# A change to a kernel

A Trainium2 kernel in raw Bass for eight cores. Each change is traced through the code before it is run; then its result is given, and at the end why.

## The inputs

From the reference program:

~~~python
kernel_name = 'mk_sandwich_d1_jaxref_r8_811da1'
~~~

The reference program's inputs, by name, type and shape, before any split over the cores:

~~~text
L0_attn_x: float32 [4, 1024, 128]
L0_attn_w_attn: float32 [384, 128]
L0_attn_b_attn: float32 [384]
L0_attn_w_proj: float32 [128, 128]
L0_attn_b_proj: float32 [128]
L0_attn_w_assign: float32 [64, 128]
L0_ffn_ln1_g: float32 [128]
L0_ffn_ln1_b: float32 [128]
L0_ffn_w_qkv: float32 [128, 384]
L0_ffn_b_qkv: float32 [384]
L0_ffn_w_o: float32 [128, 128]
L0_ffn_b_o: float32 [128]
L0_ffn_ln2_g: float32 [128]
L0_ffn_ln2_b: float32 [128]
L0_ffn_gate_w: float32 [128, 8]
L0_ffn_gate_b: float32 [8]
L0_ffn_W1: float32 [8, 128, 512]
L0_ffn_b1: float32 [8, 512]
L0_ffn_W2: float32 [8, 512, 128]
L0_ffn_b2: float32 [8, 128]
~~~

## The kernel

This version passes the check below. Parts that the changes do not touch are left out, as marked.

~~~python
import struct
from typing import Callable
from dataclasses import dataclass
import concourse.bass as bass
from concourse import mybir
from contextlib import ExitStack
P = 128
B, T, C = 4, 1024, 128
CORES = 8
OWN = B * T // CORES
H, D = 16, 8
HG, J = 4, 4
NT, NOWN = T // P, OWN // P
NCL, GS = 64, 32
NTPC = T // NCL
NCPG = GS // NTPC
NG = T // GS
E, DFF = 8, 512
FC = DFF // P
TK = T + NCL
PARTS = 3
PAIRS = [(1, 3), (1, 2), (1, 1), (2, 1), (3, 1), (2, 2)]
ROWS = len(PAIRS) * D
KROWS = ROWS + PARTS
MASKS = 64
MAX0, MAX1 = MASKS + ROWS, MASKS + KROWS
NOCT = P // NTPC
KSPAN = (NG // 2 - 1) * NCPG + GS
TABS = 8 + GS + 2 * KSPAN + NCL + NOCT
HW = 32
SCALE = float(D) ** -0.5
EPS = 1e-5
NEG = -1e30
TWO_ONES = struct.unpack("f", struct.pack("I", 0x3F803F80))[0]
fp32 = mybir.dt.float32
bf16 = mybir.dt.bfloat16
ALU = mybir.AluOpType
ACT = mybir.ActivationFunctionType
AX = mybir.AxisListType
LN_AND_EXP = 6
def over(ap, n, axis=1):
    a = ap.unsqueeze(axis)
    s = list(a.shape)
    s[axis] = n
    return a.broadcast_to(s)
class Chain:
    def __init__(self, eng, sem, n=0):
        self.eng, self.sem, self.n = eng, sem, n
    def __call__(self, ins):
        self.n += 1
        ins.then_inc(self.sem, 1)
        self.eng.wait_ge(self.sem, self.n)
class Buffers:
    pass
def program(nc, A, out):
    ctx = ExitStack()
    v = Buffers()
    with ctx:
        def sb(name, shape, dt=fp32):
            return ctx.enter_context(nc.sbuf_tensor(name, shape, dt))
        v.sem = lambda name: ctx.enter_context(nc.semaphore(name))
        dram = lambda name, shape: nc.dram_tensor(name, shape, bf16, kind="Internal").ap()
# ... lines 63 to 66 left out
        v.ps = ctx.enter_context(nc.psum_tensor("ps", [P, 8, 512], fp32))
# ... lines 68 to 71 left out
        v.hT = sb("hT", [P, T])
        v.Qst = sb("Qst", [P, 2, HG, J, 512], bf16)
        v.Kst = sb("Kst", [P, HG, J, TK], bf16)
        v.K2 = v.Qst[:, 0, :, :, :].rearrange("p g j n -> p g (j n)").rearrange("p g (j n) -> p g j n", j=2)
        v.Q2 = sb("Q2", [P, HG, 2 * OWN], bf16)
        v.Vst = sb("Vst", [P, NT, H, HW])
        v.Vcl = sb("Vcl", [P, H // 2, 2 * HW])
        work = sb("work", [P, 2 * (T + TK) + PARTS * (T + TK) // 2])
        place = [0]
        def carve(n):
            place[0] += n
            return work[:, place[0] - n:place[0]]
        v.QF, v.QR, v.KF, v.KR = (carve(w) for w in (T, T, TK, TK))
        v.Qp = carve(PARTS * T // 2).bitcast(bf16).rearrange("p (a n) -> p a n", a=PARTS)
        v.Kp = carve(PARTS * TK // 2).bitcast(bf16).rearrange("p (a n) -> p a n", a=PARTS)
        place[0] = 0
        v.ring = [carve(512) for _ in range(8)]
        v.Osb = [carve(512) for _ in range(2)]
        v.rec = carve(4 * J)
        v.hid = v.ring
        v.w1, v.w2 = sb("w1", [P, 3 * C]), sb("w2", [P, 3 * C])
        v.wp, v.wo = sb("wp", [P, C]), sb("wo", [P, C])
        v.bprow, v.borow = sb("bprow", [P, C]), sb("borow", [P, C])
        weights = v.Kst.rearrange("p g j n -> p (g j n)")[:, 0:2 * 2 * E * DFF].bitcast(fp32)
        v.W1 = weights[:, 0:E * DFF].rearrange("p (e f) -> p e f", e=E)
        v.W2 = weights[:, E * DFF:2 * E * DFF].rearrange("p (e f c) -> p e f c", e=E, f=FC)
        v.QF2, v.QR2, v.KF2, v.KR2 = (sb(n, [P, 512]) for n in ("QF2", "QR2", "KF2", "KR2"))
        v.Qp2, v.Kp2 = (sb(n, [P, PARTS, 512], bf16) for n in ("Qp2", "Kp2"))
        v.b1T = sb("b1T", [P, E, FC])
        v.b2b = sb("b2b", [P, E, C])
        v.gw, v.gbrow, v.iota = sb("gw", [P, E]), sb("gbrow", [P, E]), sb("iota", [P, E])
        tabs = sb("tabs", [P, TABS])
        place[0] = 0
        def table(n):
            place[0] += n
            return tabs[:, place[0] - n:place[0]]
        v.tabs = tabs
        v.cols, v.qtab, v.ktab, v.ctab, v.ind = (table(n) for n in (8, GS, 2 * KSPAN, NCL, NOCT))
        (v.BQ1, v.BK1, v.BQ2, v.BK2, v.G1, v.B1, v.G2, v.B2) = range(8)
        v.bvrow = sb("bvrow", [P, 2, C])
        v.eps, v.eps2 = sb("eps", [P, 1]), sb("eps2", [P, 1])
        v.load_tables = lambda act: act.add_instruction(mybir.InstLoadActFuncSet(
            name=nc.get_next_instruction_name(), act_func_set_id=LN_AND_EXP, ins=[], outs=[]))
        v.stat, v.mv = sb("stat", [P, NT, 6]), sb("mv", [P, NT, 2])
        v.small, v.shift1 = sb("small", [P, 10, NT]), sb("shift1", [P, NT])
        v.lg, v.wt = sb("lg", [P, NT]), sb("wt", [P, NT])
        v.sm, v.wT, v.sm2 = sb("sm", [NT, P]), sb("wT", [NT, P]), sb("sm2", [NT, 2, E])
        v.fill = sb("fill", [P, 512], bf16)
        v.Aw, v.cxT = sb("Aw", [P, NCL]), sb("cxT", [P, P])
        v.Mneg, v.Mres = ([sb(f"{n}{i}", [P, J * 4]) for i in range(2)] for n in ("Mneg", "Mres"))
        v.Mhalf = sb("Mhalf", [P, 2, HG, J * 4])
        v.Mpart = [sb(f"Mpart{i}", [P, PARTS * J * 4], bf16) for i in range(2)]
        v.MT = [sb(f"MT{i}", [PARTS * J * 4, P], bf16) for i in range(2)]
        v.was = sb("was", [P, NT, C])
        v.Y = v.was
        v.GL, v.red = sb("GL", [P, 6, NOWN, E]), sb("red", [P, 7, NOWN])
        v.EW = sb("EW", [P, NOWN, E])
        v.late = v.sem("late_loaded")
        v.experts_in = v.sem("experts_loaded")
        v.mask_loaded, v.maxima_set = v.sem("masks_loaded"), v.sem("maxima_rows_loaded")
        v.masked0, v.masked = v.sem("first_masks_copied"), v.sem("masks_copied")
        v.q_stored, v.k_stored = ([v.sem(f"{n}_parts_half{h}_stored") for h in range(2)] for n in "qk")
        v.c_stored, v.c_loaded = v.sem("cluster_parts_stored"), v.sem("cluster_parts_loaded")
        v.stacked1 = [[v.sem(f"stack1_{h}_{g}_loaded") for g in range(HG if h == 0 else 1)] for h in range(2)]
        v.parts_ready = {(n, a): v.sem(f"{n}_part{a}_ready") for n in "qk" for a in range(PARTS)}
        v.kc_ready = v.sem("cluster_parts_ready")
        v.stored_q2, v.stored_k2 = v.sem("query_parts2_stored"), [v.sem(f"key_parts2_half{h}_stored") for h in range(2)]
        v.rows2_set = v.sem("stage2_maxima_rows_set")
        v.stacked2 = [[v.sem(f"stack2_{h}_{g}_loaded") for g in range(HG)] for h in range(2)]
        names = {n: v.sem(f"p2_{n}") for n in Prepare2.NAMES}
        first, second = (Prepare2(v, n, names) for n in range(2))
        stages = [prepare1(A, v), attend1(A, v, first), attend2(A, v, first, second), route(v), experts(v, out)]
        with nc.Block() as block:
            @block.sync
            def _(sp):
                for stage in stages:
                    stage.sync(sp)
            @block.scalar
            def _(act):
                for stage in stages:
                    stage.scalar(act)
            @block.gpsimd
            def _(pool):
                for stage in stages:
                    stage.gpsimd(pool)
            @block.vector
            def _(dve):
                for stage in stages:
                    stage.vector(dve)
            @block.tensor
            def _(pe):
                for stage in stages:
                    stage.tensor(pe)
@dataclass
class Stage:
    sync: Callable
    scalar: Callable
    gpsimd: Callable
    vector: Callable
    tensor: Callable
def nothing(eng):
    pass
def row_stats(dve, chain, v, src, n):
    for t in range(n):
        last = dve.bn_stats(v.stat[:, t, :], src(t))
    chain(last)
    for t in range(n):
        last = dve.bn_aggr(v.mv[:, t, :], v.stat[:, t, :])
    return last
def bank(v, i, n=2):
    return v.ps[:, i:i + n, :].rearrange("p a n -> p (a n)")
def keep_busy(pe, v, i, n):
    for _ in range(n):
        pe.matmul(v.ps[:, i, :], v.fill[:, 0:P], v.fill[:, :], start=True, stop=True)
def sliding(ap, at, n, step, width):
    a = ap[:, at:at + width]
    return bass.AP(a.tensor, a.offset, [a.ap[0], [step, n], [1, width]])
def inverse_root(act, logged, n, log, out, variance, eps, scale=1.0):
    act.activation(log, variance, ACT.Ln, bias=eps[:, 0:1], scale=scale).then_inc(logged, 1)
    act.wait_ge(logged, n)
    return act.activation(out, log, ACT.Exp, scale=-0.5)
def prepare1(A, v):
    S = {n: v.sem(f"p1_{n}") for n in (
# ... lines 195 to 197 left out
    qm, km = A["c_qrows"].bitcast(bf16), A["c_krows"].bitcast(bf16)
    cols = lambda n: slice(n * 512, n * 512 + 512)
    KC = v.KF[:, T:TK]
    ready = v.parts_ready
# ... lines 202 to 210 left out
        sp.dma_start(v.tabs[:, :], A["c_tabs"]).then_inc(S["tabs"], 16)
        sp.dma_start(v.Qst[0:MASKS, 0, 0, 0, :], qm[:, cols(0)]).then_inc(v.mask_loaded, 16)
        sp.dma_start(v.Kst[0:MASKS, 0, 0, :], km).then_inc(v.mask_loaded, 16)
        sp.dma_start(v.Qst[MAX0:MAX1].rearrange("p h g j n -> p (h g j n)"), A["c_zeros"].bitcast(bf16))          .then_inc(v.maxima_set, 16)
        sp.dma_start(v.Kst[MAX0:MAX1].rearrange("p g j n -> p (g j n)"), A["c_ones"].bitcast(bf16)).then_inc(v.maxima_set, 16)
        sp.dma_start(v.bvrow[:, 0, :], A["b_v1"].partition_broadcast(P)).then_inc(S["bv"], 16)
        store(sp, 0)
    def store(eng, n):
        for a in range(PARTS):
            eng.wait_ge(ready["q", a], n + 1)
            store_part(eng, v.q1_dram[n], 0, a, v.Qp[:, a, cols(n)]).then_inc(v.q_stored[n], 16)
            eng.wait_ge(ready["k", a], n + 1)
            store_part(eng, v.k1_dram[n], 1, a, v.Kp[:, a, cols(n)]).then_inc(v.k_stored[n], 16)
    def copy_query_masks(act, g):
        first = 0 if g else 1
        act.activation(v.Qst[0:MASKS, 0, g, first:J], over(v.Qst[0:MASKS, 0, 0, 0, :], J - first), ACT.Copy)
    def copy_key_masks(act, g):
        first = 0 if g else 1
        act.activation(v.Kst[0:MASKS, g, first:J].bitcast(fp32), over(v.Kst[0:MASKS, 0, 0, :].bitcast(fp32), J - first),
                       ACT.Copy).then_inc(v.masked0, 1)
    def scalar(act):
        v.load_tables(act)
        for n in range(2):
            act.wait_ge(S["aggr"], n + 1)
            inverse_root(act, S["log"], n + 1, v.small[:, 0, n * 4:n * 4 + 4], v.small[:, 1, n * 4:n * 4 + 4],
                         v.mv[:, n * 4:n * 4 + 4, 1], v.eps).then_inc(S["root"], 1)
            act.wait_ge(S["turned"], n + 1)
            act.activation(v.hT[:, cols(n)], v.ps[:, n, :], ACT.Copy).then_inc(S["hT"], 1)
            if n == 0:
                act.dma_start(v.Qst[0:MASKS, 1].rearrange("p g j n -> p (g j) n"), over(qm[:, cols(1)], H)).then_inc(v.masked, 16)
        act.wait_ge(v.mask_loaded, 32)
        copy_query_masks(act, 0)
        for n in range(2):
            act.wait_ge(S["qf"], n + 1)
            act.activation(v.Qp[:, 0, cols(n)], v.QF[:, cols(n)], ACT.Copy).then_inc(ready["q", 0], 1)
            act.wait_ge(S["kf"], n + 1)
            act.activation(v.Kp[:, 0, cols(n)], v.KF[:, cols(n)], ACT.Copy).then_inc(ready["k", 0], 1)
            if n == 0:
                act.wait_ge(S["shifted"], 1)
                act.activation(v.wT[:, :], v.sm[:, :], ACT.Exp).then_inc(S["ex"], 1)
                copy_key_masks(act, 0)
            else:
                act.wait_ge(S["cx_ps"], 1)
                act.activation(v.cxT[:, :].rearrange("p (a c) -> p a c", a=2), over(v.ps[:, 1, 0:NCL], 2), ACT.Copy)\
                   .then_inc(S["cx"], 1)
            act.wait_ge(S["qr"], n + 1)
            act.activation(v.Qp[:, 1, cols(n)], v.QR[:, cols(n)], ACT.Copy).then_inc(ready["q", 1], 1)
            act.wait_ge(S["kr"], n + 1)
            act.activation(v.Kp[:, 1, cols(n)], v.KR[:, cols(n)], ACT.Copy).then_inc(ready["k", 1], 1)
        for a in range(PARTS):
            act.wait_ge(v.kc_ready, a + 1)
            store_part(act, v.c1_dram, 1, a, v.Kp[:, a, T:TK]).then_inc(v.c_stored, 16)
        copy_query_masks(act, 1)
        copy_key_masks(act, 1)
        store(act, 1)
        for g in (2, 3):
            copy_query_masks(act, g)
            copy_key_masks(act, g)
        act.wait_ge(v.q_stored[1], 16 * PARTS)
        load_queries(act, v, 1, slice(0, HG))
        act.wait_ge(v.k_stored[1], 16 * PARTS)
        load_keys(act, v, 1, slice(0, HG))
    def gpsimd(pool):
        chain = Chain(pool, S["const"])
        chain(pool.memset(v.Vst[:, :, :, D:HW], 0.0))
        chain(pool.memset(v.Vcl[:, :, :], 0.0))
        chain(pool.memset(v.Vst[:, :, :, D:D + 1], 1.0))
        chain(pool.memset(v.Vcl[0:64, :, D:D + 1], 1.0))
        chain(pool.memset(v.Vcl[64:P, :, HW + D:HW + D + 1], 1.0))
        pool.wait_ge(S["values"], 1)
    def vector(dve):
        chain = Chain(dve, S["chain"])
        dve.memset(v.fill[:, :], 1.0).then_inc(S["fill"], 1)
        dve.memset(v.eps[:, :], EPS)
        dve.memset(v.eps2[:, :], EPS * EPS)
        for n in range(2):
            half = range(n * 4, n * 4 + 4)
            dve.wait_ge(S[f"x{n}"], 16)
            for t in half:
                last = dve.bn_stats(v.stat[:, t, :], v.X[:, t, :])
            chain(last)
            for t in half:
                last = dve.bn_aggr(v.mv[:, t, :], v.stat[:, t, :])
            last.then_inc(S["aggr"], 1)
            dve.wait_ge(S["root"], n + 1)
            for t in half:
                dve.tensor_scalar(v.XN[:, t, :], v.X[:, t, :], v.mv[:, t, 0:1], v.small[:, 1, t:t + 1],
                                  ALU.subtract, ALU.mult).then_inc(S["norm"], 1)
        dve.wait_ge(S["was"], 16)
        dve.wait_ge(S["norm"], NT)
        chain(dve.tensor_tensor(v.was[:, :, :], v.was[:, :, :], v.XN[:, :, :], ALU.mult))
        dve.tensor_reduce(v.lg[:, :], v.was[:, :, :], AX.X, ALU.add).then_inc(S["lg"], 1)
        def value_q(n):
            dve.wait_ge(S["q_ps"], n + 1)
            dve.scalar_tensor_tensor(grouped(v.QF[:, cols(n)]), grouped(v.ps[:, 2 + n, :]), v.cols[:, v.BQ1:v.BQ1 + 1],
                                     over(v.qtab, NG // 2), ALU.add, ALU.mult).then_inc(S["qf"], 1)
        def value_k(n):
            dve.wait_ge(S["k_ps"], n + 1)
            dve.scalar_tensor_tensor(grouped(v.KF[:, cols(n)]), grouped(v.ps[:, 4 + n, :]), v.cols[:, v.BK1:v.BK1 + 1],
                                     sliding(v.ktab, n * KSPAN, NG // 2, NCPG, GS), ALU.add, ALU.mult).then_inc(S["kf"], 1)
        def rest_q(n):
            dve.wait_ge(ready["q", 0], n + 1)
            dve.wait_ge(S["qf"], n + 1)
            dve.tensor_tensor(v.QR[:, cols(n)], v.QF[:, cols(n)], v.Qp[:, 0, cols(n)], ALU.subtract).then_inc(S["qr"], 1)
        def rest_k(n):
            dve.wait_ge(ready["k", 0], n + 1)
            dve.wait_ge(S["kf"], n + 1)
            dve.tensor_tensor(v.KR[:, cols(n)], v.KF[:, cols(n)], v.Kp[:, 0, cols(n)], ALU.subtract).then_inc(S["kr"], 1)
        def last_q(n):
            dve.wait_ge(ready["q", 1], n + 1)
            dve.wait_ge(S["qr"], n + 1)
            dve.tensor_tensor(v.Qp[:, 2, cols(n)], v.QR[:, cols(n)], v.Qp[:, 1, cols(n)], ALU.subtract)\
               .then_inc(ready["q", 2], 1)
        def last_k(n):
            dve.wait_ge(ready["k", 1], n + 1)
            dve.wait_ge(S["kr"], n + 1)
            dve.tensor_tensor(v.Kp[:, 2, cols(n)], v.KR[:, cols(n)], v.Kp[:, 1, cols(n)], ALU.subtract)\
               .then_inc(ready["k", 2], 1)
        dve.wait_ge(S["tabs"], 16)
        value_q(0)
# ... lines 331 to 358 left out
        dve.tensor_copy(kc(1), v.KR[:, T:TK]).then_inc(v.kc_ready, 1)
        dve.wait_ge(v.kc_ready, 2)
        dve.tensor_tensor(kc(2), v.KR[:, T:TK], kc(1), ALU.subtract).then_inc(v.kc_ready, 1)
        last_q(1)
        last_k(1)
        dve.wait_ge(S["ident"], 16)
        dve.tensor_copy(v.identb[:, :], v.ident[:, :])
        dve.wait_ge(S["bv"], 16)
        dve.wait_ge(S["v_ps"], 1)
        dve.wait_ge(S["const"], 5)
        dve.tensor_tensor(v.Vst[:, :, :, 0:D], bank(v, 6).rearrange("p (t h d) -> p t h d", t=NT, h=H),
                          over(v.bvrow[:, 0, :].rearrange("p (h d) -> p h d", h=H), NT), ALU.add)
        for i in range(2):
            rows = slice(64 * i, 64 * i + 64)
            pairs = lambda ap: ap.rearrange("p (k i d) -> p k i d", i=2, d=D)[:, :, i, :]
            last = dve.tensor_tensor(v.Vcl[rows, :, HW * i:HW * i + D], pairs(v.ps[rows, 4, P:2 * P]),
                                     pairs(v.bvrow[rows, 0, :]), ALU.add)
        last.then_inc(S["values"], 1)
    def tensor(pe):
        pe.wait_ge(S["fill"], 1)
        keep_busy(pe, v, 7, 14)
        pe.wait_ge(S["ident"], 16)
        for n in range(2):
            for t in range(n * 4, n * 4 + 4):
                pe.wait_ge(S["norm"], t + 1)
                last = pe.transpose(v.ps[:, n, t % 4 * C:t % 4 * C + C], v.XN[:, t, :], v.ident[:, :])
            last.then_inc(S["turned"], 1)
            if n:
                pe.wait_ge(S["lg"], 1)
                pe.transpose(v.ps[0:NT, 0, 0:P], v.lg[:, :], v.ident[:, :]).then_inc(S["lgT"], 1)
            pe.wait_ge(S["w1"], 16)
            pe.wait_ge(S["hT"], n + 1)
            pe.matmul(v.ps[:, 2 + n, :], v.w1[:, 0:C], v.hT[:, cols(n)], start=True, stop=True).then_inc(S["q_ps"], 1)
            pe.matmul(v.ps[:, 4 + n, :], v.w1[:, C:2 * C], v.hT[:, cols(n)], start=True, stop=True).then_inc(S["k_ps"], 1)
        for t in range(NT):
            last = pe.matmul(v.ps[:, 6 + t // 4, t % 4 * C:t % 4 * C + C], v.hT[:, t * P:t * P + P],
                             v.w1[:, 2 * C:3 * C], start=True, stop=True)
        last.then_inc(S["v_ps"], 1)
        pe.wait_ge(S["wT"], 1)
        pe.transpose(v.ps[:, 0, 2 * P:2 * P + NT], v.sm[:, :], v.ident[0:NT, 0:NT]).then_inc(S["wback"], 1)
        pe.wait_ge(S["aw"], 1)
        for t in range(NT):
            at = t * NOCT
            last = pe.matmul(v.ps[:, 1, at:at + NOCT], v.XN[:, t, :], v.Aw[:, at:at + NOCT], start=True, stop=True)
        last.then_inc(S["cx_ps"], 1)
        pe.wait_ge(S["kf"], 1)
        pe.wait_ge(S["cx"], 1)
        pe.matmul(v.ps[:, 4, 0:NCL], v.w1[:, C:2 * C], v.cxT[:, 0:NCL], start=True, stop=True)
        pe.matmul(v.ps[:, 4, P:2 * P], v.cxT[:, :], v.w1[:, 2 * C:3 * C], start=True, stop=True).then_inc(S["ck"], 1)
        pe.wait_ge(S["qf"], 2)
        keep_busy(pe, v, 3, 36)
    return Stage(sync, scalar, gpsimd, vector, tensor)
STACKED = slice(MASKS, MASKS + ROWS)
STACKED_MAXIMA = [slice(64 * i + ROWS, 64 * i + KROWS) for i in range(2)]
def head_rows(dram, gs):
    return dram[gs.start * J * D:gs.stop * J * D].rearrange("(j d) i n -> (d i) j n", d=D)
def load_queries(eng, v, h, gs):
    eng.dma_start(v.Qst[STACKED, h, gs].rearrange("p g j n -> p (g j) n"), head_rows(v.q1_dram[h], gs))\
        .then_inc(v.stacked1[h][gs.start], 16)
def load_keys(eng, v, h, gs):
    eng.dma_start(v.Kst[STACKED, gs, :, h * 512:h * 512 + 512].rearrange("p g j n -> p (g j) n"), head_rows(v.k1_dram[h], gs))\
        .then_inc(v.stacked1[h][gs.start], 16)
def load_clusters(eng, v):
    eng.dma_start(v.Kst[STACKED, :, :, T:TK].rearrange("p g j n -> p (g j) n"), head_rows(v.c1_dram, slice(0, HG)))\
        .then_inc(v.c_loaded, 16)
def store_part(eng, dram, side, a, src):
    at = [i for i, pair in enumerate(PAIRS) if pair[side] == a + 1]
    step = at[1] - at[0] if len(at) > 1 else 1
    return eng.dma_start(dram[:, at[0]:at[-1] + 1:step, :], over(src, len(at)))
def late_loads(A, v):
    return [(v.bvrow[:, 1, :], A["b_v2"].partition_broadcast(P)), (v.w2[:, :], A["w_qkv2"]),
            (v.wp[:, :], A["w_proj"]), (v.wo[:, :], A["w_o"]),
            (v.bprow[:, :], A["b_proj"].partition_broadcast(P)), (v.borow[:, :], A["b_o"].partition_broadcast(P)),
            (v.gw[:, :], A["gate_w"]),
            (v.gbrow[:, :], A["gate_b"].partition_broadcast(P)), (v.iota[:, :], A["c_iota"]),
            (v.b1T[:, :, :], A["b1T"]), (v.b2b[:, :, :].rearrange("p e c -> p (e c)"), A["b2"].partition_broadcast(P))]
def expert_loads(A, v):
    return [(v.W1[:, :, :], A["W1"].rearrange("e p f -> p e f")),
            (v.W2[:, :, :, :].rearrange("p e f c -> p (e f) c"), A["W2"].rearrange("e (f p) c -> p (e f) c", p=P))]
def attend1(A, v, prepare):
    S = {n: v.sem(f"a1_{n}") for n in (
        "s1_full", "s1_free", "chain", "split", "turn", "mt", "rows0", "rows1", "s2_full", "exp", "av", "osb",
        "over", "normed")}
    UNITS = 2 * HG
    QU = T // 2
    TILES = QU // P
    M = J * TILES
    PIECES = TILES
    CHUNKS = 2 + TILES
    START = PIECES + 4
    TURN_AFTER, LAST_TURN_AFTER = 2, 1
    CLUSTERS = 2
    OVER_AFTER = 1
    LAG = 3
    RING = len(v.ring)
    SLOTS = 2
    place = lambda u: (u % HG, u // HG)
    PREPARE_AT = {29: 0, 31: 1, 34: 2, 37: 3, 40: 4, 42: 5, 44: 6, 46: 7}
    ONE_SLOT = 28
    def order():
        steps, waiting, due = [], [], []
        pieces = 0
        def look_ahead(want, c=0):
            nonlocal pieces
            while pieces < min(want, UNITS * PIECES):
                steps.append(("piece", pieces // PIECES, pieces % PIECES))
                pieces += 1
                if pieces == PIECES:
                    steps.append(("turn", 0, 0))
                elif pieces % PIECES == TURN_AFTER and pieces > 2 * PIECES:
                    steps.append(("turn", pieces // PIECES - 1, 0))
                if pieces == UNITS * PIECES:
                    due.append((c + LAST_TURN_AFTER, "turn", UNITS - 1, 0))
        def values(n):
            for w in waiting[:n]:
                steps.append(("av", *w))
                if w[1] == CHUNKS - 1:
                    steps.append(("copy", w[0], 0))
                    due.append((w[0] * CHUNKS + w[1] + LAG + OVER_AFTER, "over", w[0], 0))
            del waiting[:n]
        look_ahead(START)
        for c in range(UNITS * CHUNKS):
            steps.append(("chunk", c // CHUNKS, c % CHUNKS))
            waiting.append((c // CHUNKS, c % CHUNKS))
            look_ahead(2 * PIECES + 2 + (c + 1) * PIECES // CHUNKS, c)
            if len(waiting) >= LAG and (waiting[0][1] or len(waiting) > LAG):
                values(1 if waiting[0][1] else CLUSTERS)
            for event in sorted(due):
                if event[0] <= c:
                    due.remove(event)
                    steps.append(event[1:])
            if c in PREPARE_AT:
                steps.append(("prepare", 0, PREPARE_AT[c]))
        values(len(waiting))
        steps.extend(event[1:] for event in sorted(due))
        return steps
    STEPS = order()
    late = late_loads(A, v)
    v.n_late = 16 * len(late)
    v.attended1, v.n_attended1 = S["normed"], [HG, UNITS]
    v.pieces1, v.n_pieces1 = S["s1_free"], [ONE_SLOT, UNITS * PIECES]
    slot = lambda n: v.ps[:, n % 2 * 2:n % 2 * 2 + 2, :] if n < ONE_SLOT else v.ps[:, 0:2, :]
    def free_slot(pe, n):
        if n >= 2:
            pe.wait_ge(S["s1_free"], n - 1 if n <= ONE_SLOT else n)
        return slot(n)
    def sync(sp):
        sp.wait_ge(v.q_stored[0], 16 * PARTS)
        load_queries(sp, v, 0, slice(0, 1))
        sp.wait_ge(v.k_stored[0], 16 * PARTS)
        load_keys(sp, v, 0, slice(0, 1))
        sp.wait_ge(v.c_stored, 16 * PARTS)
        load_clusters(sp, v)
        for g in range(1, HG):
            load_queries(sp, v, 0, slice(g, g + 1))
            load_keys(sp, v, 0, slice(g, g + 1))
        for u in range(UNITS):
            g, h = place(u)
            sp.wait_ge(S["mt"], u + 1)
            sp.dma_start(v.Qst[MAX0:MAX1, h, g].rearrange("p j (t q) -> p (j t) q", q=P),
                         v.MT[u % SLOTS][0:PARTS * M, :]).then_inc(S[f"rows{u % SLOTS}"], 16)
            if u == 3:
                for dst, src in late:
                    sp.dma_start(dst, src).then_inc(v.late, 16)
                for rows in STACKED_MAXIMA:
                    sp.dma_start(v.Q2[rows].rearrange("p g n -> p (g n)"), A["c_zeros"].bitcast(bf16)[:, 0:2 * OWN * HG])\
                        .then_inc(v.rows2_set, 16)
        for s in range(SLOTS):
            sp.wait_ge(S[f"rows{s}"], 16 * (UNITS // SLOTS))
        sp.wait_ge(v.attended1, HG)
        for rows in STACKED_MAXIMA:
            sp.dma_start(v.Qst[rows, 0].rearrange("p g j n -> p (g j n)"), A["c_ones"].bitcast(bf16)[:, 0:H * 512])\
                .then_inc(v.rows2_set, 16)
        prepare.sync(sp)
    def spare_bank(pe, turned, overs):
        for sem, n in (("mt", turned), ("normed", overs)):
            if n:
                pe.wait_ge(S[sem], n)
    def tensor(pe):
        n1 = n2 = turned = overs = 0
        preparing = prepare.tensor(pe)
        for kind, u, k in STEPS:
            g, h = place(u)
            if kind == "prepare":
                next(preparing)
                continue
            Q, K = v.Qst[0:MAX1, h, g], v.Kst[0:MAX1, g]
            if kind == "piece":
                if k == 0:
                    pe.wait_ge(v.stacked1[h][0 if h else g], 32)
                    pe.wait_ge(v.c_loaded, 16)
                    pe.wait_ge(v.maxima_set, 32)
                    if h == 0:
                        pe.wait_ge(v.masked0, u + 1)
                    else:
                        pe.wait_ge(v.masked, 16)
                banks = free_slot(pe, n1)
                q0, k0 = k * P, h * 512 + k * P
                for j in range(J):
                    at = j % 2 * (P + NCL)
                    pe.matmul(banks[:, j // 2, at:at + P], Q[:, j, q0:q0 + P], K[:, j, k0:k0 + P],
                              start=True, stop=True)
                    last = pe.matmul(banks[:, j // 2, at + P:at + P + NCL], Q[:, j, q0:q0 + P],
                                     K[:, j, T:TK], start=True, stop=True)
                last.then_inc(S["s1_full"], 1)
                n1 += 1
            elif kind == "turn":
                pe.wait_ge(S["split"], u + 1)
                spare_bank(pe, turned, overs)
                pe.transpose(v.ps[0:PARTS * M, 7, 0:P // 2].bitcast(bf16), v.Mpart[u % SLOTS][:, 0:PARTS * M],
                             v.identb[:, :])\
                  .then_inc(S["turn"], 1)
                turned += 1
            elif kind == "chunk":
                if k == 0:
                    pe.wait_ge(S[f"rows{u % SLOTS}"], 16 * (u // SLOTS + 1))
                if n2 >= 2:
                    pe.wait_ge(S["exp"], n2 - 1)
                o = v.ps[:, 4 + n2 % 2, :]
                if k < 2:
                    for i in range(2):
                        last = pe.matmul(o[64 * i:64 * i + 64, :], K[:, 2 * k + i, T:TK],
                                         Q[:, 2 * k + i, :], start=True, stop=True)
                else:
                    q0, k0 = (k - 2) * P, h * 512 + (k - 2) * P
                    for j in range(J):
                        last = pe.matmul(o[:, j * P:j * P + P], K[:, j, k0:k0 + P], Q[:, j, q0:q0 + P],
                                         start=True, stop=True)
                last.then_inc(S["s2_full"], 1)
                n2 += 1
            elif kind == "av":
                n = u * CHUNKS + k
                pe.wait_ge(S["exp"], n + 1)
                if k == 0 and u >= 1:
                    pe.wait_ge(S["osb"], u)
                p = v.ring[n % RING]
                if k < 2:
                    last = pe.matmul(v.ps[64 * k:64 * k + 64, 6, :], v.Vcl[:, g * 2 + k, :], p[:, :],
                                     start=True, stop=False, skip_group_check=True)
                else:
                    t = k - 2
                    for j in range(J):
                        last = pe.matmul(v.ps[HW * j:HW * j + HW, 6, t * P:t * P + P],
                                         v.Vst[:, h * 4 + t, g * J + j, :], p[:, j * P:j * P + P],
                                         start=False, stop=True, skip_group_check=True)
                last.then_inc(S["av"], 1)
            elif kind == "over":
                pe.wait_ge(S["osb"], u + 1)
# ... lines 607 to 611 left out
    def vector(dve):
# ... lines 613 to 615 left out
        for kind, u, k in STEPS:
# ... lines 617 to 643 left out
            elif kind == "over":
                g, h = place(u)
                dve.wait_ge(S["over"], u + 1)
                heads = v.ps[:, 7, 0:QU].rearrange("p (t j r) -> p t j r", t=TILES, j=J)
# ... lines 648 to 671 left out
def attend2(A, v, first, prepare):
    S = {n: v.sem(f"a2_{n}") for n in (
        "slot_full", "slot_free", "chain", "chain_pool", "joined", "split", "rows0", "rows1", "s2_full", "exp", "av", "osb")}
    cuts = [(128, 128, 128, 128)] + [(256, 256)] * (HG - 2) + [(256, 128, 128)]
    spans = [(g, sum(cuts[g][:i]), cuts[g][i]) for g in range(HG) for i in range(len(cuts[g]))]
    UNITS = len(spans)
    tiles = lambda u: spans[u][2] // P
    keys = lambda u: 512 // spans[u][2]
    by_head = lambda g: max(cuts[g]) == P
    def halves_of(u):
        g, q0, nq = spans[u]
        return v.Mhalf[:, :, g, q0 // P * 4:(q0 + nq) // P * 4]
    def stack(u):
        g, q0, nq = spans[u]
        if by_head(g):
            return v.Q2[:, g].rearrange("p (j n) -> p j n", j=2)[:, :, q0:q0 + nq]
        return v.Q2[:, g, 2 * q0:2 * q0 + 2 * nq].rearrange("p (j n) -> p j n", j=2)
    loads_of = lambda g: 16 * 2 * (1 + (1 if by_head(g) else len(cuts[g])))
    steps_of = lambda u: NT // keys(u) * 2
    pieces_of = lambda u: tiles(u) * 2 * 2
    EARLY = 14
    PREPARE_AT = {0: (0, 1), 1: (2,), 2: (3,), 3: (4,), 4: (5,), 5: (6,), 7: (7,)}
    LEAD, TURN_LEAD = 6, 3
    TURN_AFTER, OVER_AFTER = 3, 1
    LAG, GROUP = 2, 2
    RING, BANKS = len(v.ring), 3
    SLOTS = 2
    def order():
        steps, waiting, due = [], [], []
        pieces = [(u, k) for u in range(UNITS) for k in range(0, pieces_of(u), 2)][:EARLY]
        pieces += [(u, k) for u in range(UNITS) for k in range(pieces_of(u)) if (u, k) not in pieces]
        ready = [pieces.index((u, pieces_of(u) - 1)) + 1 for u in range(UNITS)]
        fills = [(u, k) for u in range(UNITS) for k in range(steps_of(u))]
        done = 0
        start = [sum(steps_of(w) for w in range(u)) for u in range(UNITS)]
        want = [max(ready[u] for u in range(UNITS) if max(0, start[u] - LEAD) <= c)
                for c in range(len(fills))]
        for c in reversed(range(len(fills) - 1)):
            want[c] = max(want[c], want[c + 1] - 1 - (c < 16 and c % 2))
        def look_ahead(want):
            nonlocal done
            while done < min(want, len(pieces)):
                u, k = pieces[done]
                for part in PREPARE_AT.get(done, ()):
                    steps.append(("prepare", 0, part))
                steps.append(("piece", u, k))
                done += 1
                if k == pieces_of(u) - 1:
                    due.append((done + TURN_AFTER - (u == 0), "turn", u, 0))
                for event in sorted(due):
                    if event[0] <= done:
                        due.remove(event)
                        steps.append(event[1:])
        overs = []
        for c, (u, k) in enumerate(fills):
            look_ahead(want[c])
            for event in sorted(due):
                if start[event[2]] <= c + TURN_LEAD:
                    due.remove(event)
                    steps.append(event[1:])
            steps.append(("fill", u, k))
            waiting.append((u, k))
            if len(waiting) >= LAG + GROUP or c == len(fills) - 1:
                while len(waiting) >= (LAG + GROUP if c < len(fills) - 1 else 1):
                    for w in waiting[:GROUP]:
                        assert w[0] == waiting[0][0]
                    steps.append(("av", waiting[0][0], waiting[0][1] // GROUP))
                    last = waiting[GROUP - 1]
                    del waiting[:GROUP]
                    if last[1] == steps_of(last[0]) - 1:
                        steps.append(("copy", last[0], 0))
                        overs.append((c + OVER_AFTER, last[0]))
            for at, w in list(overs):
                if at <= c:
                    overs.remove((at, w))
                    steps.append(("over", w, 0))
        steps.extend(("over", w, 0) for at, w in overs)
        return steps
    STEPS = order()
    slots = [(kind, u) for kind, u, k in STEPS if kind in ("piece", "turn", "over")]
    turned, normed = ([slots.index((kind, u)) + 1 for u in range(UNITS)] for kind in ("turn", "over"))
    heavy = expert_loads(A, v)
    v.attended2, v.n_attended2 = S["slot_free"], len(slots)
    def sync(sp):
        halves = [(i, slice(64 * i, 64 * i + ROWS)) for i in range(2)]
        def queries(g):
            for i, rows in halves:
                src = head_rows(v.q2_dram, slice(g, g + 1))[:, i::2, :]
                if by_head(g):
                    sp.dma_start(v.Q2[rows, g].rearrange("p (j n) -> p j n", j=2), src).then_inc(v.stacked2[0][g], 16)
                else:
                    for u in range(UNITS):
                        if spans[u][0] == g:
                            q0, nq = spans[u][1:]
                            sp.dma_start(stack(u)[rows, :, :], src[:, :, q0:q0 + nq]).then_inc(v.stacked2[0][g], 16)
        def keys_of(g, h):
            for i, rows in halves:
                sp.dma_start(v.K2[:, g][rows, :, h * 512:h * 512 + 512], head_rows(v.k2_dram[h], slice(g, g + 1))[:, i::2, :])\
                    .then_inc(v.stacked2[h][g], 16)
        sp.wait_ge(v.stored_q2, 16 * PARTS)
        sp.wait_ge(v.stored_k2[0], 16 * PARTS)
        for g in range(HG):
            queries(g)
            keys_of(g, 0)
        prepare.sync(sp)
        sp.wait_ge(v.stored_k2[1], 16 * PARTS)
        for g in range(HG):
            keys_of(g, 1)
        sp.wait_ge(v.attended1, v.n_attended1[1])
        sent = [0, 0]
        for u in range(UNITS):
            g, q0, nq = spans[u]
            R = PARTS * 2 * tiles(u)
            sp.wait_ge(S["slot_free"], turned[u])
            for i in range(2):
                into = stack(u)[64 * i + ROWS:64 * i + KROWS, :, :]
                sp.dma_start(into if nq == P else into.rearrange("p j (t q) -> p (j t) q", q=P),
                             v.MT[u % SLOTS][i * R:i * R + R, :]).then_inc(S[f"rows{u % SLOTS}"], 16)
            sent[u % SLOTS] += 32
# ... lines 791 to 796 left out
    def tensor(pe):
        n1 = n2 = groups = 0
        def free_slot():
            if n1 >= 2:
                pe.wait_ge(S["slot_free"], n1 - 1)
            return slot(n1)
        preparing = prepare.tensor(pe)
        for kind, u, k in STEPS:
# ... lines 805 to 808 left out
            Q, K = stack(u), v.K2[:, g]
            if kind == "piece":
                t, jp, half = k // 4, k // 2 % 2, k % 2
                if k < 2:
                    pe.wait_ge(v.stacked2[half][g], 32 if half else loads_of(g))
                    pe.wait_ge(v.rows2_set, 64)
                if n1 < 2:
# ... lines 816 to 818 left out
                for i in range(2):
                    rows = slice(64 * i, 64 * i + KROWS)
                    last = pe.matmul(banks[:, i, :], Q[rows, jp, t * P:t * P + P],
                                     K[rows, jp, half * 512:half * 512 + 512], start=True, stop=True)
                last.then_inc(S["slot_full"], 1)
                n1 += 1
            elif kind == "turn":
                R = PARTS * 4 * tiles(u)
# ... lines 827 to 831 left out
            elif kind == "fill":
                if k == 0:
                    pe.wait_ge(S[f"rows{u % SLOTS}"], rows_in(u))
                if n2 >= 2:
                    pe.wait_ge(S["exp"], n2 - 1)
                else:
                    pe.wait_ge(prepare.done, prepare.n_done)
                jp, kt = k % 2, k // 2 * keys(u)
                for a in range(keys(u)):
                    for i in range(2):
                        rows = slice(64 * i, 64 * i + KROWS)
                        last = pe.matmul(v.ps[:, 4 + (n2 + i) % BANKS, a * nq:a * nq + nq],
                                         K[rows, jp, (kt + a) * P:(kt + a) * P + P], Q[rows, jp, :],
# ... lines 845 to 866 left out
    def vector(dve):
# ... lines 868 to 870 left out
        for kind, u, k in STEPS:
# ... lines 872 to 879 left out
            if kind == "piece":
# ... lines 881 to 884 left out
                if k == pieces_of(u) - 1:
                    M = 4 * tiles(u)
# ... lines 887 to 891 left out
            elif kind == "turn":
                R = PARTS * 4 * tiles(u)
# ... lines 894 to 897 left out
            elif kind == "over":
                M = J * tiles(u)
# ... lines 900 to 910 left out
    def gpsimd(pool):
        prepare.gpsimd(pool)
        chain = Chain(pool, S["chain_pool"])
        for u in range(UNITS):
            s, M = u % SLOTS, 4 * tiles(u)
            m, r = (x[s][:, 0:M].rearrange("p (i n) -> p i n", i=2) for x in (v.Mneg, v.Mres))
            by_part = v.Mpart[s][:, 0:PARTS * M].rearrange("p (i a n) -> p i a n", i=2, a=PARTS)
            part = [by_part[:, :, a, :] for a in range(PARTS)]
            pool.wait_ge(S["joined"], u + 1)
            if u >= SLOTS:
                pool.wait_ge(S["slot_free"], turned[u - SLOTS])
            chain(pool.tensor_copy(part[0], m))
            chain(pool.tensor_tensor(r, m, part[0], ALU.subtract))
            chain(pool.tensor_copy(part[1], r))
            pool.tensor_tensor(part[2], r, part[1], ALU.subtract).then_inc(S["split"], 1)
# ... lines 926 to 948 left out
def project(pe, v, t, w):
    return pe.matmul(v.ps[:, t, 0:C], v.hT[:, t * P:t * P + P], w[:, :], start=True, stop=True)
class Prepare2:
    NAMES = ("att_turned", "att", "y_ps", "y", "chain", "aggr", "log", "root", "norm", "turned", "hT", "q_ps", "k_ps", "v_ps",
             "qf", "kf", "q1", "k1", "qr", "kr", "q2", "k2", "q3", "k3", "z", "values")
    PER_HALF = {"y": 4, "chain": 3, "aggr": 2, "log": 3, "root": 2, "norm": 4}
    def __init__(self, v, n, S):
        self.v, self.n, self.S = v, n, S
        self.done, self.n_done = S["values"], n + 1
        self.tiles = range(n * 4, n * 4 + 4)
        self.cols = slice(n * 512, n * 512 + 512)
        self.at, self.y_at, self.q_at, self.k_at, self.v_at = ((2, 3, 3, 2, 3), (4, 5, 5, 6, 7))[n]
        self.small = lambda k: v.small[:, k, n * 4:n * 4 + 4]
        self.col = lambda k: v.cols[:, k:k + 1]
    def wait(self, eng, name, n):
        eng.wait_ge(self.S[name], n + self.n * self.PER_HALF.get(name, 1))
    def tensor(self, pe):
        v, S, n, tiles = self.v, self.S, self.n, self.tiles
# ... lines 967 to 998 left out
    def scalar(self, act):
        v, S, n = self.v, self.S, self.n
# ... lines 1001 to 1018 left out
        for a, rest, whole in ((0, v.QF2, v.KF2), (1, v.QR2, v.KR2)):
            if n == 0:
                self.wait(act, "qr" if a else "qf", 1)
                act.activation(v.Qp2[:, a, :], rest[:, :], ACT.Copy).then_inc(S[f"q{a + 1}"], 1)
            self.wait(act, "kr" if a else "kf", 1)
            if n:
                act.wait_ge(v.stored_k2[0], 16 * PARTS)
# ... lines 1026 to 1029 left out
        v, S, n, tiles = self.v, self.S, self.n, self.tiles
# ... lines 1031 to 1033 left out
        def spreads():
            for t in tiles:
                last = dve.bn_aggr(v.mv[:, t, :], v.stat[:, t, :])
            last.then_inc(S["aggr"], 1)
# ... lines 1038 to 1097 left out
    def gpsimd(self, pool):
        v, S = self.v, self.S
        if self.n == 0:
            self.wait(pool, "z", 1 + NOWN)
            pool.wait_ge(v.late, v.n_late)
            pool.tensor_tensor(v.Z[:, :, :], v.Z[:, :, :], over(v.borow[:, :], NOWN), ALU.add)
    def sync(self, sp):
        v, S, n = self.v, self.S, self.n
        for a in range(PARTS):
            if n == 0:
                self.wait(sp, f"q{a + 1}", 1)
                store_part(sp, v.q2_dram, 0, a, v.Qp2[:, a, :]).then_inc(v.stored_q2, 16)
            self.wait(sp, f"k{a + 1}", 1)
            store_part(sp, v.k2_dram[n], 1, a, v.Kp2[:, a, :]).then_inc(v.stored_k2[n], 16)
def route(v):
    S = {n: v.sem(f"r_{n}") for n in (
# ... lines 1114 to 1117 left out
    def tensor(pe):
        pe.wait_ge(v.attended2, v.n_attended2)
        for t in range(NOWN):
            last = pe.transpose(v.ps[:, 4, t * C:t * C + C], v.XN[:, t, :], v.ident[:, :])
        last.then_inc(S["att_turned"], 1)
        pe.wait_ge(S["att"], 1)
        for t in range(NOWN):
            project(pe, v, t, v.wo).then_inc(S["y_ps"], 1)
        for t in range(NOWN):
            pe.wait_ge(S["norm"], t + 1)
            last = pe.transpose(v.ps[:, 5, t * C:t * C + C], v.XN[:, t, :], v.ident[:, :])
        last.then_inc(S["turned"], 1)
    def scalar(act):
        act.wait_ge(S["att_turned"], 1)
        act.activation(v.hT[:, 0:OWN], v.ps[:, 4, :], ACT.Copy).then_inc(S["att"], 1)
        act.wait_ge(S["aggr"], 1)
        inverse_root(act, S["log"], 1, log, rstd, v.mv[:, 0:NOWN, 1], v.eps).then_inc(S["root"], 1)
        act.wait_ge(S["turned"], 1)
        act.activation(v.hT[:, 0:OWN], v.ps[:, 5, :], ACT.Identity, bias=col(v.B2), scale=col(v.G2))\
           .then_inc(S["hT"], 1)
# ... lines 1138 to 1155 left out
def experts(v, out):
    S = {n: v.sem(f"e_{n}") for n in (
# ... lines 1158 to 1160 left out
    def out_bank(e, t):
        return 4 + e % 2 if e < E - 1 else (5, 6, 7, 4)[t]
    def tensor(pe):
        pe.wait_ge(v.experts_in, 32)
        pe.wait_ge(v.routed, 1)
        def hidden(e):
            for f in range(FC):
                if e:
                    pe.wait_ge(S["relu"], (e - 1) * FC + f + 1)
                pe.matmul(v.ps[:, f, :], v.W1[:, e, f * P:f * P + P], v.hT[:, 0:OWN], start=True, stop=True)\
                  .then_inc(S["hid_ps"], 1)
# ... lines 1172 to 1207 left out
    def vector(dve):
        chain = Chain(dve, S["chain"])
        def finish(t):
            dve.wait_ge(S["root"], t + 1)
            chain(dve.tensor_scalar(v.Z[:, t, :], v.Z[:, t, :], v.mv[:, t, 0:1], rstd[:, t:t + 1],
                                    ALU.subtract, ALU.mult))
            dve.scalar_tensor_tensor(v.Z[:, t, :], v.X[:, t, :], v.shift1[:, t:t + 1], v.Z[:, t, :],
                                     ALU.subtract, ALU.add).then_inc(S["fin"], 1)
# ... lines 1216 to 1239 left out
        def add_b2(e):
            for t in range(NOWN):
                last = dve.scalar_tensor_tensor(v.Z[:, t, :], v.b2b[:, e, :], v.EW[:, t, e:e + 1], v.Z[:, t, :],
                                                ALU.mult, ALU.add)
            chain(last)
        add_b2(0)
        for e in range(E):
            if e + 1 < E:
                add_b2(e + 1)
            for t in range(NOWN):
                if e == E - 1 and t < NOWN - 1:
                    dve.wait_ge(S["out_tile"], t + 1)
                else:
                    dve.wait_ge(S["out_ps"], e + 1)
                last = dve.scalar_tensor_tensor(v.Z[:, t, :], v.ps[:, out_bank(e, t), t * C:t * C + C],
# ... lines 1255 to 1266 left out
    def sync(sp):
        for t in range(NOWN):
            sp.wait_ge(S["fin"], t + 1)
            sp.dma_start(out[t * P:t * P + P, :], v.Z[:, t, :]).then_inc(S["stored"], 16)
        sp.wait_ge(S["stored"], 16 * NOWN)
    return Stage(sync, scalar, nothing, vector, tensor)
def constants(half):
# ... lines 1274 to 1276 left out
    def table(pos):
        ang = np.asarray(pos, f)[:, None] * div
        s = np.stack([np.sin(ang), np.cos(ang)], axis=-1).reshape(len(pos), D).astype(f)
        a = np.stack([s[:, :D // 2], s[:, D // 2:]], axis=-1).reshape(len(pos), D)
        return np.ascontiguousarray(np.tile(a, (1, H)).T)
    t = (np.arange(T) + half * OWN) % T
    c = (np.arange(NCL) + half * (OWN // NTPC)) % NCL
    p = np.arange(P)
    group, place = t // GS, t % GS
    g, r = np.arange(NG)[:, None], np.arange(GS)[:, None]
    qmask = np.concatenate([group[None] == g, place[None] == r]).astype(f)
    allowed = np.concatenate([np.concatenate([group[None] == g, c[None] < g * NCPG], 1),
                              np.concatenate([place[None] <= r, np.ones((GS, NCL), bool)], 1)])
    kmask = np.where(allowed, f(0), f(NEG))
    upper = lambda a: np.ascontiguousarray((np.ascontiguousarray(a, f).view(np.uint32) >> 16).astype(np.uint16))
    return {
# ... lines 1293 to 1296 left out
        "c_iota": np.tile(np.arange(E, dtype=f), (P, 1)),
# ... lines 1298 to 1302 left out
def kernel(**inputs):
# ... lines 1304 to 1319 left out
    for core in range(CORES):
# ... lines 1321 to 1328 left out
    A = {n[3:]: nc.dram_tensor(n, x.shape, mybir.dt.from_np(x.dtype), kind="ExternalInput").ap()
         for n, x in maps[0].items()}
    out = nc.dram_tensor("out_dram", (OWN, C), fp32, kind="ExternalOutput").ap()
# ... lines 1332 to 1335 left out
~~~

## The check

Each version is built for the chip and then run in the instruction-level simulator with its race detector on. The run must end, and the outputs must be finite and agree with the reference within bounds. A version can fail by a data race, a semaphore race, a deadlock, NaN or inf, wrong values, a read of memory that it has not written, or a refusal by the build. The simulator fills memory that was never written with NaN and refuses most reads of bytes that still belong to an earlier tile.

## Change 1, to the kernel above

~~~diff
--- before.py
+++ after.py
@@ -132,7 +132,7 @@
         v.masked0, v.masked = v.sem("first_masks_copied"), v.sem("masks_copied")
         v.q_stored, v.k_stored = ([v.sem(f"{n}_parts_half{h}_stored") for h in range(2)] for n in "qk")
         v.c_stored, v.c_loaded = v.sem("cluster_parts_stored"), v.sem("cluster_parts_loaded")
-        v.stacked1 = [[v.sem(f"stack1_{h}_{g}_loaded") for g in range(HG if h == 0 else 1)] for h in range(2)]
+        v.stacked1 = [v.sem(f"stack1_{g}_loaded") for g in range(HG)]
         v.parts_ready = {(n, a): v.sem(f"{n}_part{a}_ready") for n in "qk" for a in range(PARTS)}
         v.kc_ready = v.sem("cluster_parts_ready")
         v.stored_q2, v.stored_k2 = v.sem("query_parts2_stored"), [v.sem(f"key_parts2_half{h}_stored") for h in range(2)]
@@ -267,9 +267,7 @@
             copy_query_masks(act, g)
             copy_key_masks(act, g)
         act.wait_ge(v.q_stored[1], 16 * PARTS)
-        load_queries(act, v, 1, slice(0, HG))
         act.wait_ge(v.k_stored[1], 16 * PARTS)
-        load_keys(act, v, 1, slice(0, HG))
     def gpsimd(pool):
         chain = Chain(pool, S["const"])
         chain(pool.memset(v.Vst[:, :, :, D:HW], 0.0))
@@ -414,10 +412,10 @@
     return dram[gs.start * J * D:gs.stop * J * D].rearrange("(j d) i n -> (d i) j n", d=D)
 def load_queries(eng, v, h, gs):
     eng.dma_start(v.Qst[STACKED, h, gs].rearrange("p g j n -> p (g j) n"), head_rows(v.q1_dram[h], gs))\
-        .then_inc(v.stacked1[h][gs.start], 16)
+        .then_inc(v.stacked1[gs.start], 16)
 def load_keys(eng, v, h, gs):
     eng.dma_start(v.Kst[STACKED, gs, :, h * 512:h * 512 + 512].rearrange("p g j n -> p (g j) n"), head_rows(v.k1_dram[h], gs))\
-        .then_inc(v.stacked1[h][gs.start], 16)
+        .then_inc(v.stacked1[gs.start], 16)
 def load_clusters(eng, v):
     eng.dma_start(v.Kst[STACKED, :, :, T:TK].rearrange("p g j n -> p (g j) n"), head_rows(v.c1_dram, slice(0, HG)))\
         .then_inc(v.c_loaded, 16)
@@ -453,6 +451,7 @@
     RING = len(v.ring)
     SLOTS = 2
     place = lambda u: (u % HG, u // HG)
+    AHEAD = 3
     PREPARE_AT = {29: 0, 31: 1, 34: 2, 37: 3, 40: 4, 42: 5, 44: 6, 46: 7}
     ONE_SLOT = 28
     def order():
@@ -509,7 +508,7 @@
         load_keys(sp, v, 0, slice(0, 1))
         sp.wait_ge(v.c_stored, 16 * PARTS)
         load_clusters(sp, v)
-        for g in range(1, HG):
+        for g in range(1, AHEAD):
             load_queries(sp, v, 0, slice(g, g + 1))
             load_keys(sp, v, 0, slice(g, g + 1))
         for u in range(UNITS):
@@ -517,6 +516,12 @@
             sp.wait_ge(S["mt"], u + 1)
             sp.dma_start(v.Qst[MAX0:MAX1, h, g].rearrange("p j (t q) -> p (j t) q", q=P),
                          v.MT[u % SLOTS][0:PARTS * M, :]).then_inc(S[f"rows{u % SLOTS}"], 16)
+            if u + AHEAD < UNITS:
+                g, h = place(u + AHEAD)
+                sp.wait_ge(v.q_stored[h], 16 * PARTS)
+                load_queries(sp, v, h, slice(g, g + 1))
+                sp.wait_ge(v.k_stored[h], 16 * PARTS)
+                load_keys(sp, v, h, slice(g, g + 1))
             if u == 3:
                 for dst, src in late:
                     sp.dma_start(dst, src).then_inc(v.late, 16)
@@ -545,7 +550,7 @@
             Q, K = v.Qst[0:MAX1, h, g], v.Kst[0:MAX1, g]
             if kind == "piece":
                 if k == 0:
-                    pe.wait_ge(v.stacked1[h][0 if h else g], 32)
+                    pe.wait_ge(v.stacked1[g], 32 * (h + 1))
                     pe.wait_ge(v.c_loaded, 16)
                     pe.wait_ge(v.maxima_set, 32)
                     if h == 0:
~~~

### Trace

1. The hunks, in order.
 - Semaphores: `v.stacked1` goes from four per-group semaphores for half 0 plus one for half 1 to four, one per group `g`, serving both halves.
 - `prepare1.scalar`: the two whole-half loads of half 1 (Qst rows 64..111 of half 1, Kst columns 512..1023) leave the Activation queue. The waits on `q_stored[1]` and `k_stored[1]` stay.
 - `load_queries` and `load_keys` now increment `v.stacked1[gs.start]` whatever `h` is.
 - `AHEAD = 3` is new.
 - `attend1.sync`: the opening loop loads groups 1 and 2 only. Trip `u` then loads unit `u + 3` after its maxima-row DMA, with waits on `q_stored[h]` and `k_stored[h]`.
 - `attend1.tensor`: the piece wait becomes `pe.wait_ge(v.stacked1[g], 32 * (h + 1))`.

2. Are all eight units loaded once? Group 0 is loaded before the loop and groups 1 and 2 in it. Trips 0 to 4 satisfy `u + AHEAD < UNITS` and load units 3, 4, 5, 6, 7, where `place(u)` gives (3,0), (0,1), (1,1), (2,1), (3,1). Trips 5 to 7 load nothing. Units 0..7 are all covered, each with one query DMA and one key DMA.

3. Are the slices legal and right? For unit 4 the destination is `v.Qst[STACKED, 1, 0:1]`, 48 partitions by 4 heads by 512, and `head_rows` takes 32 DRAM rows into (8·6 = 48) by 4 by 512. The key load writes `v.Kst[STACKED, 0:1, :, 512:1024]` with the same shape. The half-0 loads use these same forms. The issuer is SP, with no cast and no transpose. The new names `g, h` overwrite the trip's own values, but only after the row DMA; the `u == 3` block uses neither.

4. Can the shared semaphore be met by the wrong increments? On `stacked1[0]`, unit 0's loads bring it to 32 and unit 4's to 64. The Trainium skill's DMA page warns that two DMAs sharing a semaphore can meet an intermediate wait with mixed increments. Each wait here is for the sum of everything issued so far: 32 is both half-0 DMAs complete, provided no half-1 increment can arrive before that wait has passed.

5. That proviso, group by group. Unit 4 is loaded in trip 1, after `sp.wait_ge(S["mt"], 2)`. The name and use of `mt` tie its second count to the MT tile of unit 1, which comes from the transpose in step "turn" of unit 1. The increment of `mt` itself is in left-out lines. PE issues that turn after the pieces of unit 1, hence after the unit 0 piece wait on `stacked1[0]`. In general group `g` of half 1 is loaded in trip `g + 1`, after the turn of unit `g + 1`, while the 32 wait was made by PE at unit `g`. So the 32 wait precedes every half-1 increment. For trip 4, unit 7 on `stacked1[3]` comes after unit 4's turn, beyond unit 3's wait. The semaphore closes on the order PE wait, turn, `mt`, SP issue.

6. Can SP and PE wait on each other for ever? SP needs `mt` of unit `u` to load unit `u + 3`. PE's order from `look_ahead`: pieces 0..3, turn 0, pieces 4..7 as `START` is 8. Turn 1 follows ten pieces, turn 2 fourteen, turn 3 eighteen, turn 4 twenty-two. Unit 3's first piece is number 12 from zero, needing turn 0: already issued. Unit 4 starts at piece 16 and needs turn 1, at ten. Unit 5 at 20 needs turn 2, at fourteen. Unit 6 at 24 needs turn 3, at eighteen. Unit 7 at 28 needs turn 4, at twenty-two. Each needed turn precedes the blocked piece on PE.

7. Chunks also sit between pieces. A chunk waits on `rows{u % SLOTS}`, and SP issues the row DMA of trip `u` before that trip's load waits. Trip 1's row DMA stands behind trip 0's waits on `q_stored[0]` and `k_stored[0]`, which SP met before the loop. Trip 2's stands behind trip 1's waits on `q_stored[1]` and `k_stored[1]`.

8. Can those last two stall? `store(act, 1)` issues three query stores and three key stores of half 1, 48 each, in `prepare1.scalar` before any attend stage on that engine. Its printed waits are on `ready` and earlier prepare semaphores, none of them raised by attend1. Activation itself still waits for both counts before leaving `prepare1`. No cycle comes from there.

9. Is the DRAM read ordered? `q1_dram[1]` and `k1_dram[1]` are written by Activation's DMAs and now read by SP's. The DMA page says that only the full completion count shows the data landed. SP waits for `16 * PARTS` on each before its load, and exactly three stores increment each. The move of queue loses no ordering.

10. Do the later writes collide with running reads? PE's instructions for the half-0 units read Qst half 0, Kst columns 0..511 and T..TK; half-1 pieces already issued by then read another group than the one being loaded. The new half-1 loads write Qst half 1 and columns 512..1023 of their own group, disjoint bytes. Trip 0's load for unit 3 writes group 3 of half 0, first read by PE at unit 3 after its 32 wait. The mask rows are 0..63 and the maxima rows 112..114, outside 64..111.

11. What did the removed Activation loads shield? `v.Osb` overlays `KR` and `Qp` in `work`, so the half-1 stores must have read their sources first. The two Activation waits are kept, so its later work stays behind the stores. The cluster path is unchanged through `c_stored` and `c_loaded`.

12. Do half-1 pieces see all their inputs? At `k == 0` PE waits `stacked1[g]` at 64 and `masked` at 16. Formerly one wait covered all four groups; now each of units 4 to 7 has its own. Chunks and values of the same unit follow on PE, so they inherit it.

13. Later overlays: the ones written to `Qst[rows, 0]` touch half 0 only, after `attended1` reaches `HG`. Expert weights overlay Kst; the issue of those loads is in left-out lines, but every unit's load has been waited for by PE at 64 before its pieces. The other left-out lines of `vector`, `scalar` and `tensor` could name `stacked1`; all printed uses match the new form.

14. Weighing: no fault was found. The riskiest access is the reuse of `stacked1[g]` for both halves, with the SP loads moved behind `mt`; it is closed by `sp.wait_ge(S["mt"], u + 1)` together with PE's piece and turn order. The version should run to the end with the same values.

Verdict before the run: it passes the check (chance of passing: 91 in 100).

### Result

The version passed the check. It also gave the right result on a Trainium2 chip.

## Why change 1 passed

A near version failed with a data race:

~~~text
RaceCondition: Single-core race (core 0)
WRITE(work) without proper synchronization with prior op READ(work) that updates q_parts_half1_stored to 16, but this WRITE only waited on q_parts_half1_stored >= 0. The prior op is SDMA packets on HWDGE queue of Activation (qActDynamicHW) engines 0,1,2,3,4,5,6,7,8,9,10,11,12,13,14,15 (#4 on engine 0).
Prior Instruction I-287 : ACT DMACopy wait:S[q_part0_ready]>=2 out=[dt.bfloat16@q_parts1_set+393216:[[3072, 128], [512, 3], [1, 512]]] in=[dt.bfloat16@work_set+8960:[[14784, 128], [0, 3], [1, 512]]] queue=qActDynamicHW mode=Copy oob_is_err=True cce_op=AluOpType.bypass single_packet=False ant_dge_precooked=True  update:S[q_parts_half1_stored]+=16
[cut]
~~~

From that version to this one:

~~~diff
--- before.py
+++ after.py
@@ -267,4 +267,6 @@
             copy_query_masks(act, g)
             copy_key_masks(act, g)
+        act.wait_ge(v.q_stored[1], 16 * PARTS)
+        act.wait_ge(v.k_stored[1], 16 * PARTS)
     def gpsimd(pool):
         chain = Chain(pool, S["const"])
~~~

The deciding rule is the code's own overlay plus the message's demand that a write wait for a DMA's read. `work` is carved twice. `v.Qp` starts at fp32 column 4224, each part 512 columns wide. After `place[0] = 0`, `v.ring` takes 0..4095, `v.Osb` 4096..5119 and `v.rec` 5120..5135.

`store(act, 1)` issues DMAs that read `v.Qp` half 1 and returns before they finish. Issue on Activation is not completion. With the two loads gone, `act.wait_ge(v.q_stored[1], 16 * PARTS)` is what still holds Activation's attention stage behind those reads.

The near version differs by exactly the two Activation waits. Its message names a read at `work_set+8960` in bf16, which is fp32 column 4480: `v.Qp[:, 0, cols(1)]`, columns 4480..4735. Both `v.Osb` buffers, 4096..4607 and 4608..5119, cross it. The write had waited for `q_parts_half1_stored >= 0` only. The writer is not printed; it is likely the copy into `v.Osb` in the left-out part of `attend1`. SP's own wait on `q_stored[1]` comes in trip 1 and did not order that write.

`v.Kp` starts at 5760, beyond the carved overlay, so the message ties to the query wait; dropping only the key wait is not run.

The trace in hindsight. Step 11 decided it: it saw that "`v.Osb` overlays `KR` and `Qp`" and that the Activation waits were kept, which is the very hazard the near version hit. `v.rec` overlays `Qp` too, in part 1. No step's conclusion is false, but step 13 words one wait too widely: PE waits for 64 only before the pieces of units 4 to 7, and for 32 before those of units 0 to 3. The recount of the turns agrees: after 4, 10, 14, 18 and 22 pieces, ahead of pieces 12, 16, 20, 24 and 28. Step 11 also relied on the left-out writer of `v.Osb`; steps 5 and 6 on the left-out increment of `mt`; step 13 on the left-out expert loads. The pass settles these for the simulator, and the right result on the chip was observed separately. Step 14 ranked the reused `stacked1` as riskiest, while the near version broke at the overlay.

To carry over. When DMA loads move off a queue, check whether the waits in front of them also protect the source of earlier stores from a later overlay of the same buffer, and compute the overlapping columns.
